# A change to a kernel

A Trainium2 kernel in raw Bass. Each change is traced through the code before it is run; then its result is given, and at the end why.

## The inputs

From the reference program:

~~~python
kernel_name = 'mk_conv_preact_d4_conv_nhwc256_r4_734199'
~~~

The reference program's inputs, by name, type and shape:

~~~text
x: float32 [8, 32, 32, 64]
L0_conv_wg: float32 [3, 3, 64]
L0_conv_wg1: float32 [3, 3, 64]
L0_conv_g_gamma: float32 [64]
L0_conv_g_beta: float32 [64]
L0_conv_g_mean: float32 [64]
L0_conv_g_var: float32 [64]
L0_conv_g1_gamma: float32 [64]
L0_conv_g1_beta: float32 [64]
L0_conv_g1_mean: float32 [64]
L0_conv_g1_var: float32 [64]
L0_conv_out_gamma: float32 [64]
L0_conv_out_beta: float32 [64]
L0_conv_out_mean: float32 [64]
L0_conv_out_var: float32 [64]
L1_conv_kernel: float32 [3, 3, 64, 64]
L1_conv_bias: float32 [64]
L2_conv_ln_g: float32 [64]
L2_conv_ln_b: float32 [64]
L2_conv_in_proj_w: float32 [256, 64]
L2_conv_conv_w: float32 [128, 4]
L2_conv_conv_b: float32 [128]
L2_conv_x_proj_w: float32 [36, 128]
L2_conv_dt_proj_w: float32 [128, 4]
L2_conv_dt_proj_b: float32 [128]
L2_conv_A_log: float32 [128, 16]
L2_conv_D: float32 [128]
L2_conv_out_proj_w: float32 [64, 128]
L2_conv_proj_w: float32 [64, 64]
L2_conv_proj_b: float32 [64]
L2_conv_skip_scale: float32 [1]
~~~

## The kernel

This version passes the check below. Parts that the changes do not touch are left out, as marked.

~~~python
import concourse.bass as bass
from concourse import mybir
from contextlib import ExitStack
fp32 = mybir.dt.float32
bf16 = mybir.dt.bfloat16
ALU = mybir.AluOpType
ACT = mybir.ActivationFunctionType
AX = mybir.AxisListType
B, H, W, C = 8, 32, 32, 64
PAIRS = B // 2
HALVES = PAIRS // 2
L = H * W
P = 128
BLK = L // P
HB = 16
BANK = 512
D_STATE = 16
STEPS = 5
OFF_PE = 3
PE_TAPS = [9 * w + tap for w in range(2) for tap in range(OFF_PE, 9)]
FRAME = (H + 2) * (W + 2)
GN_EPS, BN_EPS, LN_EPS = 1e-5, 1e-3, 1e-5
DT = 0.2
VEC = ["g_gamma", "g_beta", "g_mean", "g_var", "g1_gamma", "g1_beta", "g1_mean", "g1_var",
       "out_gamma", "out_beta", "out_mean", "out_var", "conv_bias", "ln_g", "ln_b", "proj_b",
       "m_conv_b", "m_dt_b", "m_D", "skip"]
V = {n: i for i, n in enumerate(VEC)}
V_WG = len(VEC)
V_CONVW = V_WG + 18
V_ALOG = V_CONVW + 4
NVEC = V_ALOG + D_STATE
MAT = ["ident", "neg_ident", "group_mean", "roll_up", "roll_down", "roll_diff", "dct"]
M = {n: i for i, n in enumerate(MAT)}
def fused_blocks(nc, x, vec, mats, conv_w, in_w, xbc_w, xdt_w, dtp_w, out_w, proj_w, out):
    ctx = ExitStack()
    with ctx:
        def sb(name, cols, dt=fp32, parts=P):
            return ctx.enter_context(nc.sbuf_tensor(name, [parts, cols], dt))
        sems = {}
        def S(name):
            if name not in sems:
                sems[name] = ctx.enter_context(nc.semaphore("s_" + name))
            return sems[name]
# ... lines 44 to 60 left out
        sel = ctx.enter_context(nc.sbuf_tensor("sel", [96, D_STATE * P], bf16))
        def mt(name):
            return mat[:, M[name] * P:(M[name] + 1) * P]
        def vc(name):
            return vecs[:, V[name]:V[name] + 1]
        ident = mt("ident")
        PS = [ctx.enter_context(nc.psum_tensor(f"ps{i}", [P, 2 * BANK], fp32)) for i in range(4)]
# ... lines 68 to 73 left out
        A, D = [], []
# ... lines 75 to 93 left out
        F = [{"X2": D[k]["X2"]} for k in range(2)]
# ... lines 95 to 100 left out
        UU = [D[0]["W4"], D[0]["W5"], D[1]["W4"], D[1]["W5"]]
        DA, HS = [[D[0][f"W{2 * m + q}"] for q in range(2)] for m in (0, 2)]
        ROWS = sb("ROWS", L)[:, :]
        TB = [ROWS, D[1]["R1"]]
        BT = D[0]["HI32"].rearrange("p (k j n) -> p k j n", k=BLK, n=D_STATE)
        CB = [D[0]["W2"], D[0]["W3"], D[1]["W0"], D[1]["W1"]]
        HC = [D[1]["W2"], D[1]["W3"]]
        rows = nc.dram_tensor("bc_rows", [4, 2 * D_STATE, L], fp32, kind="Internal").ap()
        block = ctx.enter_context(nc.Block())
        def img(t):
            return t[:, 0:L].rearrange("p (h w) -> p h w", h=H)
        def frm(t):
            return t[:, 0:FRAME].rearrange("p (h w) -> p h w", h=H + 2)
        def wrapped(t):
            return t[:, :].rearrange("p (h w) -> p h w", h=H)
        def blk(t, k):
            return t[:, k * P:(k + 1) * P]
        def half(t, n):
            return t[:, n * BANK:(n + 1) * BANK]
        SCANS = 4 * D_STATE
        X_STEPS = [s for s in range(9, SCANS, 2)]
        Z_STEPS = [s for s in range(SCANS) if s not in X_STEPS]
        def rows_f32(j):
            return ROWS[32 * j:32 * j + 32, :]
        def du_block(j, n):
            if j % 2 == 0:
                return blk(D[1]["W4"], n)
            return blk(D[n // 4]["END"], n % 4)
        def turned(h, j):
            return 5 * h + [1, 3, 4, 5][j]
        ROWS_TURNED = 2
        def g_count(h, g):
            return [[1, 2, 3, 5], [4, 6, 7, 8]][h][g]
        def g_stats(h, g):
            return 3 * g_count(h, g) - 2
        def g_var(h, g):
            return 3 * g_count(h, g) - 1
        def g_shift(h, g):
            return 3 * g_count(h, g)
        def conv_ps(h, k, w):
            return PS[1] if h > 0 and k == 1 and w == 1 else PS[2 * k + 1 - w]
        def final_ps(h, k):
            return PS[3] if last_tail(h, k) else PS[2]
        def last_tail(h, k):
            return k == 1 and h == HALVES - 1
        def pixel_ps(h, k):
            return PS[0] if last_tail(h, k) else PS[2]
        def dct_ps(h, k):
            return PS[1] if last_tail(h, k) else PS[2]
        def g_ps(h, g, k):
            if g == 3:
                return final_ps(h, k)
            return PS[2] if g == 0 and h > 0 else PS[2 * k + 1]
        def two_images(j, name):
            return D[j // 2][name][:, (j % 2) * L:(j % 2) * L + L]
        def plain(eng):
            eng.sem_inc(S("waited"), 1)
        ONE = 1
        PRIMED = ["mix0", "mix1", "bcs0", "bcs1", "y_read"]
        def sobel_sums(eng, tt, k, h):
            fr, sob = frm(A[k]["fr"]), S(f"a{k}_sob")
            eng.wait_ge(S(f"a{k}_fri"), 4 * h + 4)
            tt(A[k]["X"].rearrange("p (h w) -> p h w", w=W), fr[:, :, 0:32], fr[:, :, 2:34], ALU.add).then_inc(sob, 1)
            tt(A[k]["Y"].rearrange("p (h w) -> p h w", w=W), fr[:, :, 2:34], fr[:, :, 0:32], ALU.subtract).then_inc(sob, 1)
        x_pix = x.rearrange("b (k q) w c -> b (q w) k c", q=4)
        def load_x(eng, h, k):
            for b in range(2):
                dst = xres[k][:, :].rearrange("p (k b c) -> p b k c", b=2, c=C)[:, b]
                eng.dma_start(dst, x_pix[4 * h + 2 * k + b]).then_inc(S("next_x" if h else f"loaded{k}"), 16)
        out_v = out.rearrange("b l (kb kq) c -> b kq l kb c", kq=4)
        def store_quarter(eng, h, k, kq):
            src = F[k]["OT"][32 * kq:32 * kq + 32, :].rearrange("l (kb b c) -> l kb b c", b=2, c=C)
            for b in range(2):
                eng.dma_start(out_v[4 * h + 2 * k + b][kq], src[:, :, b]).then_inc(S(f"stored{k}"), 16)
        @block.sync
        def _(sp):
            for name in PRIMED:
                sp.sem_inc(S(name), 1)
            sp.dma_start(vecs[:, :], vec).then_inc(S("vecs"), 16)
            sp.dma_start(mat[:, :], mats).then_inc(S("mats"), 16)
            for dst, src in [(convw[:, :], conv_w), (inw[:, :], in_w), (xbcw[:, 0:96], xbc_w), (xbcw[:, 96:P], xbc_w[:, 0:32]), (xdtw[:, :], xdt_w), (dtpw[:, :], dtp_w),
                             (outw[:, :], out_w), (projw[:, :], proj_w)]:
                sp.dma_start(dst, src).then_inc(S("weights"), 16)
            def store_rows(h, j):
                sp.wait_ge(S("bcf"), 4 * h + j + 1)
                if j > 1:
                    sp.wait_ge(S(f"rows{j % 2}"), 32 * h + 16)
                sp.dma_start(rows[j], rows_f32(j)).then_inc(S(f"rows{j % 2}"), 16)
            def load_row(dst, j, row, done):
                sp.dma_start(dst[:, :], rows[j, row, :].partition_broadcast(P)).then_inc(S(done), 16)
            def c_row(h, s):
                j = s // D_STATE
                if s % D_STATE == 0:
                    sp.wait_ge(S(f"rows{j % 2}"), 32 * h + 16 * (j // 2 + 1))
                if s >= 4:
                    sp.wait_ge(S("hc"), SCANS * h + s - 3)
                load_row(CB[s % 4], j, D_STATE + s % D_STATE, f"c{s % 4}")
            def store_out(h, k):
                sp.wait_ge(S("ot"), 2 * h + k + (2 if last_tail(h, k) else 1))
                plain(sp)
                for kq in range(2 if last_tail(h, k) else 4):
                    store_quarter(sp, h, k, kq)
            for h in range(HALVES):
# ... lines 204 to 207 left out
                store_rows(h, 2)
                sp.wait_ge(S("xs1"), 2 * h + 2)
                plain(sp)
                c_row(h, 2)
                c_row(h, 3)
                store_rows(h, 3)
                if h + 1 < HALVES:
                    for k in range(2):
                        sp.wait_ge(S("X2"), 2 * h + k + 1)
                        plain(sp)
                        load_x(sp, h + 1, k)
# ... lines 219 to 223 left out
            for k in range(2):
                sp.wait_ge(S(f"stored{k}"), 128 * HALVES)
        @block.gpsimd
        def _(pool):
            tt = nc.gpsimd.tensor_tensor
            pool.memset(cpow[:, :], -0.5).then_inc(S("bn_rstd"), 1)
            pool.wait_ge(S("bn_rstd"), 1)
            pool.wait_ge(S("setup"), 3)
            tt(par[:, 6:9], par[:, 6:9], cpow[:, 0:3], ALU.pow).then_inc(S("bn_rstd"), 1)
            def root(t, h, g, k):
                pool.wait_ge(S(f"group{k}"), g_var(h, g))
                tt(t["gn"][:, 0:1], t["gn"][:, 0:1], cpow[:, 0:1], ALU.pow).then_inc(S(f"grstd{k}"), 1)
            def layer_root(t, n):
                pool.wait_ge(S("lvar"), n)
                tt(t["r"][:, :], t["v"][:, :], cpow[:, :], ALU.pow).then_inc(S("lrstd"), 1)
            def relu_part(h, j):
                pool.wait_ge(S("sp"), 4 * h + j + 1)
                pool.wait_ge(S(f"rx{j // 2}"), 2 * h + j % 2 + 1)
                du = two_images(j, "DU")
                tt(du, du, two_images(j, "DL"), ALU.subtract).then_inc(S("spw"), 1)
            def delta_u(h, j):
                pool.wait_ge(S("delta"), 4 * h + j + 1)
                tt(two_images(j, "DU"), two_images(j, "DL"), two_images(j, "XS"), ALU.mult).then_inc(S("du"), 1)
            def state_times_c(h, s):
                pool.wait_ge(S("scan"), SCANS * h + s + 1)
                pool.wait_ge(S(f"c{s % 4}"), 16 * (D_STATE * h + s // 4 + 1))
                if s >= 2:
                    pool.wait_ge(S("sum"), SCANS * h + s - 1)
                tt(HC[s % 2], HS[s % 2], CB[s % 4], ALU.mult).then_inc(S("hc"), 1)
            def gradient_product(h, k):
                a = A[k]
                pool.wait_ge(S("a_XYone"), 2 * h + k + 1)
                tt(a["XY"][:, 0:L], a["X"][:, 0:L], a["Y"][:, 0:L], ALU.mult).then_inc(S("a_XY"), 1)
            def times_D(h, k, w):
                a = A[k]
                if w == 0:
                    pool.wait_ge(S("a_D"), 2 * h + k + 1)
                    if h > 0:
                        pool.wait_ge(S("t2"), 2 * h - 1 + k)
                        pool.wait_ge(S("stored0"), 128 * h)
                pool.wait_ge(S(f"a{k}_gg1"), 2 * h + w + 1)
                out_, in_ = [("G1", "g1"), ("G", "g")][w]
                tt(a[out_][:, :], a[in_][:, :], a["Dc"][:, :], ALU.mult).then_inc(S(f"a{k}_G"), 1)
            def source_and_previous(h, k):
                a = A[k]
                f_in = frm(a["fz"])[:, 1:33, 1:33]
                pool.wait_ge(S("a_P0"), 2 * h + k + 1)
                tt(img(a["Sc"]), img(a["Sc"]), f_in, ALU.mult).then_inc(S("a_Sc"), 1)
                pool.wait_ge(S(f"a{k}_G"), 2 * h + 2)
                pool.wait_ge(S("a_div"), 2 * h + k + 1)
                tt(img(a["g"]), img(a["P0"]), f_in, ALU.mult).then_inc(S(f"a{k}_g"), 1)
            for k in range(2):
                load_x(pool, 0, k)
            for k in range(2):
                root(A[k], 0, 0, k)
            for h in range(HALVES):
                if h == 0:
                    sobel_sums(pool, tt, 1, h)
                    gradient_product(h, 0)
                    gradient_product(h, 1)
                    times_D(h, 0, 0)
                    times_D(h, 0, 1)
                    source_and_previous(h, 0)
                else:
                    gradient_product(h, 0)
                    layer_root(D[1], 4 * (h - 1) + 4)
                    times_D(h, 0, 0)
                    sobel_sums(pool, tt, 1, h)
                    root(D[1], h - 1, 3, 1)
                    times_D(h, 0, 1)
                    source_and_previous(h, 0)
                    gradient_product(h, 1)
                times_D(h, 1, 0)
                times_D(h, 1, 1)
                source_and_previous(h, 1)
                with pool.Fori(0, STEPS) as t:
                    for k in range(2):
                        a, it = A[k], STEPS * h + t
                        hw = wrapped(a["hw"])
                        pool.wait_ge(S("a_Q6"), 2 * h + k + 1)
                        pool.wait_ge(S(f"a{k}_act"), 3 * it + 1)
                        tt(img(a["R"]), img(a["Pmx"]), hw[:, :, 0:32], ALU.mult)
                        tt(img(a["XY"]), img(a["G"]), hw[:, :, 2:34], ALU.mult).then_inc(S(f"a{k}_x"), 1)
                        pool.wait_ge(S(f"a{k}_x"), 2 * it + 1)
                        tt(a["G1"][:, :], a["R"], a["XY"], ALU.add).then_inc(S(f"a{k}_x"), 1)
                for k in range(2):
                    root(D[k], h, 1, k)
                for k in range(2):
                    root(D[k], h, 2, k)
                    layer_root(D[k], 4 * h + k + 1)
                relu_part(h, 0)
                relu_part(h, 1)
                delta_u(h, 0)
                relu_part(h, 2)
                delta_u(h, 1)
                for s in range(SCANS):
                    state_times_c(h, s)
                    if s == 5:
                        relu_part(h, 3)
                    if s in (10, 25):
                        delta_u(h, 2 + s // 16)
                    if h + 1 < HALVES and s in (15, 23):
                        root(A[s // 16], h + 1, 0, s // 16)
                    if s == 38:
                        layer_root(D[0], 4 * h + 3)
                    if s == 50:
                        root(D[0], h, 3, 0)
            layer_root(D[1], 4 * HALVES)
            root(D[1], HALVES - 1, 3, 1)
        @block.tensor
        def _(pe):
            mm = nc.tensor.matmul
            pe.wait_ge(S("mats"), 16)
            pe.wait_ge(S("weights"), 16 * 8)
            mm(PS[3][:, 0:P], xdtw[:, :], dtpw[:, :], start=True, stop=True).then_inc(S("dtw_ps"), 1)
            pe.wait_ge(S("dtw"), 1)
            pe.wait_ge(S("setup"), 3 + len(PE_TAPS) + 1)
            def transposes(src, dst):
                for n in range(BLK):
                    last = nc.tensor.transpose(blk(dst, n), blk(src, n), ident)
                return last
            def group_mean(t, h, g, k):
                pe.wait_ge(S(f"group{k}"), g_stats(h, g))
                mm(g_ps(h, g, k)[:, 0:2], mt("group_mean"), t["ag"][:, 0:2], start=True, stop=True).then_inc(S(f"gmean{k}"), 1)
            def conv_taps(ps, taps, frame, n, chosen, first=0):
                for tap in chosen:
                    dy, dx = tap // 3, tap % 3
                    last = mm(half(ps, n), taps(tap), frame[:, dy + HB * n:dy + HB * n + HB, dx:dx + W],
                              start=(tap == first), stop=(tap == 8))
                return last
            def project(ps, w, src):
                for n in range(2):
                    last = mm(half(ps, n)[0:w.shape[1], :], w, half(src, n), start=True, stop=True)
                return last
            def x_channels(h, k, ps):
                if h == 0:
                    pe.wait_ge(S(f"loaded{k}"), 32)
                else:
                    pe.wait_ge(S("next_x"), 64 * h)
                transposes(xres[k], ps).then_inc(S("a_xT"), 1)
# ... lines 364 to 387 left out
            def rolls(h, k):
                a = A[k]
                pe.wait_ge(S("a_Py"), 4 * h + 2 * k + 1)
                if h > 0 and k == 0:
                    pe.wait_ge(S("a_merge"), 4 * h + 4)
                project(PS[2 * k + 1], mt("roll_down"), a["Pmy"]).then_inc(S("a_rollm"), 1)
                pe.wait_ge(S("a_Py"), 4 * h + 2 * k + 2)
                pe.wait_ge(S("a_Pe"), 2 * h + k + 1)
                project(PS[2 * k], mt("roll_up"), a["R"]).then_inc(S("a_rollp"), 1)
            def conv_part(k, n, chosen):
                return conv_taps(PS[2 * k], lambda tap: blk(convw, tap), frm(D[k]["cfz"]), n, chosen)
            def n2_pixels(h, k):
                pe.wait_ge(S("n2"), 2 * h + k + 1)
                transposes(D[k]["N2"], PS[2 * k]).then_inc(S("n2T"), 1)
            def xn_channels(h, k):
                pe.wait_ge(S("xn"), 2 * h + k + 1)
                transposes(D[k]["XN"], PS[2 * k + 1]).then_inc(S("xnT"), 1)
# ... lines 405 to 412 left out
                if b == 1:
                    pe.wait_ge(S(f"r1{k}"), i)
                    pe.wait_ge(S("bcf"), 4 * h + 2 * k + 1)
                for n in range(2):
                    last = mm(half(PS[2 * k + 1], n), inw[:, 2 * P * b + P:2 * P * b + 2 * P], half(d["XNC"], n), start=True, stop=True)
                last.then_inc(S(f"z{k}"), 1)
            def x_proj(h, k, b):
                i = 2 * h + b
                xs = D[k]["XS"][:, b * L:b * L + L]
                pe.wait_ge(S(f"xs{k}"), i + 1)
                project(PS[2 * k], dtw[:, :], xs).then_inc(S(f"dt{k}"), 1)
                pe.wait_ge(S(f"sz{k}"), i + 1)
                project(PS[2 * k + 1], xbcw[:, :], xs).then_inc(S(f"bc{k}"), 1)
            def b_rows(h, s):
                if s >= 2:
                    pe.wait_ge(S("scan"), SCANS * h + s - 1)
                for n in range(2):
                    last = mm(half(PS[s % 2], n), blk(sel, s % D_STATE), half(two_images(s // D_STATE, "BCS"), n)[0:96, :], start=True, stop=True)
                last.then_inc(S("bb"), 1)
            def turn_scaled(h, s):
                i = X_STEPS.index(s)
                pe.wait_ge(S("scaled"), len(X_STEPS) * h + i + 1)
                pe.wait_ge(S("scan"), SCANS * h + s - 1)
                transposes(TB[i % 2], PS[s % 2]).then_inc(S("bb"), 1)
            def fill(h, s):
                if s in Z_STEPS:
                    b_rows(h, s)
                if s in X_STEPS:
                    turn_scaled(h, s)
            def turn_du(h, j):
                pe.wait_ge(S("du"), 4 * h + j + 1)
                transposes(two_images(j, "DU"), PS[2]).then_inc(S("turned"), 1)
            def turn_rows(h):
                pe.wait_ge(S("kept"), turned(h, 0))
                transposes(ROWS, PS[2]).then_inc(S("turned"), 1)
            def sum_of(h, s):
                j, first = s // D_STATE, s % D_STATE == 0
                if first:
                    pe.wait_ge(S("y_read"), ONE + 4 * h + j)
                    plain(pe)
                pe.wait_ge(S("hc"), SCANS * h + s + 1)
                for n in range(2):
                    last = mm(half(PS[3], n), ident, half(HC[s % 2], n), start=first, stop=True, skip_group_check=True)
                last.then_inc(S("sum"), 1)
                if first:
                    for n in range(2):
                        mm(half(PS[3], n), diagD[:, :], half(two_images(j, "XS"), n), start=False, stop=True, skip_group_check=True)
            def skip(k):
                for n in range(BLK):
                    mm(blk(PS[2], n), blk(D[k]["XNC"], n), skipI[:, :], start=(n % 4 == 0), stop=False, skip_group_check=True)
            def out_proj(h, j):
                k, b = j // 2, j % 2
                pe.wait_ge(S("y_read"), ONE + 4 * h + j + 1)
                for n in range(BLK):
                    last = mm(blk(PS[2], n)[:, C * b:C * b + C], blk(D[k]["SZ"], BLK * b + n), outw[:, :],
                              start=False, stop=True, skip_group_check=True)
                if b == 1:
                    last.then_inc(S("mo"), 1)
            def xn2_channels(h, k):
                pe.wait_ge(S("xn2"), 2 * h + k + 1)
                transposes(F[k]["XN"], final_ps(h, k)).then_inc(S("xn2T"), 1)
            def last_proj(h, k):
                pe.wait_ge(S("v1"), 2 * h + k + 1)
                project(PS[2], projw[:, :], F[k]["V1"]).then_inc(S("proj"), 1)
            def x3_pixels(h, k):
                pe.wait_ge(S("X3"), 2 * h + k + 1)
                if not last_tail(h, k):
                    pe.wait_ge(S(f"group{k}"), g_var(h, 3))
                transposes(F[k]["X3"], pixel_ps(h, k)).then_inc(S("n3T"), 1)
            def first_dct(h, k):
                pe.wait_ge(S("t1"), 2 * h + k + 1)
                for n in range(BLK):
                    last = mm(blk(dct_ps(h, k), n), blk(F[k]["T1"], n), mt("dct"), start=True, stop=True, skip_group_check=True)
                last.then_inc(S("dct1"), 1)
            def a2_pixels(h, k):
                pe.wait_ge(S("a2"), 2 * h + k + 1)
                transposes(F[k]["A2"], pixel_ps(h, k)).then_inc(S("a2T"), 1)
            def keep_x3(h, k):
                if last_tail(h, k):
                    pe.wait_ge(S(f"group{k}"), g_var(h, 3))
                else:
                    pe.wait_ge(S("t2"), 2 * h + k + 1)
                for n in range(BLK):
                    mm(blk(final_ps(h, k), n), blk(F[k]["X3"], n), ident, start=(n % 4 == 0), stop=False, skip_group_check=True)
            def second_dct(h, k):
                pe.wait_ge(S("t2"), 2 * h + k + 1)
                for n in range(2):
                    last = mm(half(final_ps(h, k), n), mt("dct"), half(F[k]["T2"], n), start=False, stop=True, skip_group_check=True)
                last.then_inc(S("final"), 1)
# ... lines 502 to 658 left out
        def _(act):
            def av(out_, in_, func, scale=1.0, bias=0.0, accum_out=None):
                return nc.scalar.activation(out_, in_, func, bias=bias, scale=scale, accum_out=accum_out)
            def gnorm(t, out_, in_, h, g, k):
                act.wait_ge(S(f"group{k}"), g_shift(h, g))
                return av(out_, in_, ACT.Identity, t["gn"][:, 0:1], t["gn"][:, 1:2])
# ... lines 665 to 668 left out
            act.wait_ge(S("par"), 6)
            act.wait_ge(S("setup"), 3 + len(PE_TAPS) + 6)
            def frames(h, k):
                a = A[k]
# ... lines 673 to 683 left out
            def first_taps(h, k):
                act.wait_ge(S("a_fz"), 2 * h + k + 1)
                for name, w in [("g1", 0), ("g", 1)]:
                    col = V_WG + 9 * (1 - w)
                    av(img(A[k][name]), frm(A[k]["fz"])[:, 0:H, 0:W], ACT.Identity, vecs[:, col:col + 1]).then_inc(S("a_tap0"), 1)
            def squares(h, k):
                a = A[k]
                act.wait_ge(S("a_sobel"), 2 * h + k + 1)
                av(a["Dc"][:, 0:L], a["R"][:, 0:L], ACT.Square, 0.5).then_inc(S(f"a{k}_sq"), 1)
                av(a["Kx"][:, 0:L], a["XY"][:, 0:L], ACT.Square, 0.5).then_inc(S(f"a{k}_sq"), 1)
                act.wait_ge(S(f"a{k}_sq"), 2 * h + 2)
                av(a["X"][:, 0:L], a["Dc"][:, 0:L], ACT.Identity, 1.0, 1.0)
                av(a["Y"][:, 0:L], a["Kx"][:, 0:L], ACT.Identity, 1.0, 1.0).then_inc(S("a_XYone"), 1)
            def reciprocal(h, k):
                a = A[k]
                act.wait_ge(S("a_den"), 4 * h + 2 * k + 2)
                av(a["R"], a["sden"], ACT.Ln).then_inc(S("a_rec"), 1)
                act.wait_ge(S("a_rec"), 4 * h + 2 * k + 1)
                av(a["R"], a["R"], ACT.Exp, -1.0).then_inc(S("a_rec"), 1)
            def relu(h, k, w):
                t = A[k]["g1" if w == 0 else "g"]
                c = 2 - 2 * w
                act.wait_ge(S("a_merge"), 4 * h + 2 * k + w + 1)
                av(t, t, ACT.Relu, par[:, c:c + 1], par[:, c + 1:c + 2]).then_inc(S(f"a{k}_gg1"), 1)
            def from_D(h, k):
                a = A[k]
                act.wait_ge(S("a_D"), 2 * h + k + 1)
                av(a["P0"], a["Dc"], ACT.Identity, 2.0, -1.0)
                if h > 0:
                    act.wait_ge(S(f"stored{k}"), 128 * h)
                av(a["Sc"], a["Dc"], ACT.Identity, 2 * DT).then_inc(S("a_P0"), 1)
            def wrap(h, k, t):
                hw = wrapped(A[k]["hw"])
                act.wait_ge(S(f"a{k}_h"), (STEPS + 1) * h + t + 1)
                av(hw[:, :, 0:1], hw[:, :, 32:33], ACT.Identity)
                av(hw[:, :, 33:34], hw[:, :, 1:2], ACT.Identity).then_inc(S(f"a{k}_act"), 1)
            def field(k):
                hc = wrapped(A[k]["hw"])[:, :, 1:33]
                av(img(PS[2 * k + 1]), hc, ACT.Identity).then_inc(S(f"a{k}_act"), 1)
            def seed(h, k):
                act.wait_ge(S("a_Sc"), 2 * h + k + 1)
                av(PS[2 * k][:, :], A[k]["Sc"], ACT.Identity).then_inc(S(f"a{k}_act"), 1)
            def norm2(h, k):
                gnorm(D[k], D[k]["N2"], D[k]["X2"], h, 2, k).then_inc(S("n2"), 1)
            def square(h, k, g):
                act.wait_ge(S("xc"), 4 * h + 2 * g + k + 1)
                av([D, F][g][k]["SQ"], (PS[2] if g == 1 else PS[2 * k])[:, :], ACT.Square).then_inc(S("csq"), 1)
            def layer_scale(h, k):
                act.wait_ge(S("xnT"), 2 * h + k + 1)
                av(D[k]["XNC"], PS[2 * k + 1][:, :], ACT.Identity, vc("ln_g"), vc("ln_b")).then_inc(S("xnc"), 1)
            def silu_x(h, k, b):
                i = 2 * h + b
                act.wait_ge(S(f"cconv{k}"), 4 * i + 4)
                av(D[k]["XS"][:, b * L:b * L + L], D[k]["XI"], ACT.Silu, 1.0, vc("m_conv_b")).then_inc(S(f"xs{k}"), 1)
            def first_part(h, k, b):
                d, i = D[k], 2 * h + b
                act.wait_ge(S(f"bc{k}"), i + 1)
                if b == 1:
                    act.wait_ge(S(f"bcs{k}"), ONE + (i if k == 0 else 4 * h + 2))
                av(d["HI"][0:96, :], PS[2 * k + 1][0:96, :], ACT.Identity).then_inc(S(f"bfpart{k}"), 1)
            def abs_x(h, k, b):
                d, i, cols = D[k], 2 * h + b, slice(b * L, b * L + L)
                act.wait_ge(S(f"dt{k}"), i + 1)
                av(d["DL"][:, cols], PS[2 * k][:, :], ACT.Abs, 1.0, vc("m_dt_b")).then_inc(S(f"absx{k}"), 1)
            def exp_of(h, j):
                act.wait_ge(S(f"absx{j // 2}"), 2 * h + j % 2 + 1)
                av(two_images(j, "DL"), two_images(j, "DL"), ACT.Exp, -1.0).then_inc(S("ex"), 1)
            def ln_of(h, j):
                act.wait_ge(S("sp"), 4 * h + j + 1)
                av(UU[j], UU[j], ACT.Ln).then_inc(S("ln"), 1)
            def middle(h, k, b):
                d, i, cols = D[k], 2 * h + b, slice(b * L, b * L + L)
                act.wait_ge(S(f"r1{k}"), i + 1)
                av(d["BCS"][0:96, cols], d["R1"][0:96, :], ACT.Identity).then_inc(S(f"bfpart{k}"), 1)
            def hi_rows(h, b):
                cols = slice(b * L, b * L + L)
                act.wait_ge(S("bcs1"), ONE + 4 * h + 2 * b + 1)
                av(D[1]["BCS"][0:32, cols], D[1]["HI"][0:32, :], ACT.Identity).then_inc(S("bcs1"), 1)
            def silu_z(h, k, b):
                act.wait_ge(S(f"z{k}"), 2 * h + b + 1)
                av(D[k]["SZ"][:, b * L:b * L + L], PS[2 * k + 1][:, :], ACT.Silu).then_inc(S(f"sz{k}"), 1)
            def decay(h, s):
                if s < SCANS:
                    j, q = s // D_STATE, s % 2
                    if s % D_STATE == 0:
                        act.wait_ge(S("delta"), 4 * h + j + 1)
                    if s >= 2:
                        act.wait_ge(S("scan"), SCANS * h + s - 1)
                    if s % D_STATE == 0:
                        plain(act)
                    av(DA[q], two_images(j, "DL"), ACT.Exp, Amat[:, s % D_STATE:s % D_STATE + 1]).then_inc(S("da"), 1)
            def keep_du(h, j):
                act.wait_ge(S("turned"), turned(h, j))
                if j >= 2:
                    act.wait_ge(S("scaled"), len(X_STEPS) * h + sum(1 for s in X_STEPS if s < D_STATE * (j - 1)))
                if j == 0:
                    act.wait_ge(S("delta"), 4 * h + 3)
                    av(D[1]["W4"], PS[2][:, :], ACT.Identity).then_inc(S("kept"), 1)
                elif j == 2:
# ... lines 783 to 786 left out
            def keep_b(h):
                act.wait_ge(S("turned"), 5 * h + ROWS_TURNED)
                act.wait_ge(S("bcs0"), ONE + 2 * h + 2)
                ps = PS[2][:, :].rearrange("p (k j n) -> p k j n", k=BLK, n=2 * D_STATE)
                av(BT, ps[:, :, :, 0:D_STATE], ACT.Identity).then_inc(S("kept"), 1)
            def scaled_input(h, s):
# ... lines 793 to 800 left out
                if i == 0 or X_STEPS[i - 1] // D_STATE < j:
                    act.wait_ge(S("kept"), turned(h, j) if i else 5 * h + ROWS_TURNED)
                for n in range(BLK):
                    last = av(blk(TB[i % 2], n), du_block(j, n), ACT.Identity, BT[:, n, j, s % D_STATE:s % D_STATE + 1])
                last.then_inc(S("scaled"), 1)
            def keep_rows(h, k, b):
                act.wait_ge(S(f"bc{k}"), 2 * h + b + 1)
                av(rows_f32(2 * k + b), PS[2 * k + 1][96:128, :], ACT.Identity).then_inc(S("bcf"), 1)
            def copy_x3(h, k):
                act.wait_ge(S("n3T"), 2 * h + k + 1)
                av(F[k]["T1"], pixel_ps(h, k)[:, :], ACT.Identity).then_inc(S("t1"), 1)
            def scale(h, k):
                act.wait_ge(S("dct1"), 2 * h + k + 1)
                act.wait_ge(S(f"group{k}"), g_shift(h, 3))
                a2, ps = F[k]["A2"].rearrange("p (k w) -> p w k", k=H), dct_ps(h, k)[:, :].rearrange("p (w k) -> p w k", w=W)
                av(a2[:, :, 1:H], ps[:, :, 1:H], ACT.Identity, D[k]["gn"][:, 0:1])
                av(a2[:, :, 0:1], ps[:, :, 0:1], ACT.Identity, D[k]["gn"][:, 0:1], D[k]["gn"][:, 1:2]).then_inc(S("a2"), 1)
            def copy_a2(h, k):
                act.wait_ge(S("a2T"), 2 * h + k + 1)
                av(F[k]["T2"], pixel_ps(h, k)[:, :], ACT.Identity).then_inc(S("t2"), 1)
            def copy_out(h, k):
                act.wait_ge(S("final"), 2 * h + k + 1)
                cols = slice(0, BANK if last_tail(h, k) else L)
                av(F[k]["OT"][:, cols], final_ps(h, k)[:, cols], ACT.Identity).then_inc(S("ot"), 1)
            def keep_x(h, k, ps):
                act.wait_ge(S("a_xT"), 2 * h + k + 1)
                av(xres[k][:, :], ps[:, :], ACT.Identity).then_inc(S("a_x"), 1)
            def small_mean(h, k):
                m = D[k]["m"]
                act.wait_ge(S(f"lstep{k}"), 4 * h + 3)
                av(m[:, :], m[:, :], ACT.Identity, 1.0 / C).then_inc(S("lmean"), 1)
            def small_variance(h, k):
                v = D[k]["v"]
                act.wait_ge(S(f"lstep{k}"), 4 * h + 4)
                av(v[:, :], v[:, :], ACT.Identity, 1.0 / C, par[:, 12:13]).then_inc(S("lvar"), 1)
            def keep_x_sums(h, k):
                ag = A[k]["ag"]
                act.wait_ge(S("a_xT"), 2 * h + k + 1)
                av(xres[k][:, :], PS[2][:, :], ACT.Square, accum_out=ag[:, 1:2]).then_inc(S(f"gstep{k}"), 1)
                act.wait_ge(S(f"gstep{k}"), 5 * g_count(h, 0) - 4)
                av(xres[k][:, :], PS[2][:, :], ACT.Identity, accum_out=ag[:, 0:1]).then_inc(S("a_x"), 1)
                act.wait_ge(S("a_x"), 2 * h + k + 1)
                act.sem_inc(S(f"group{k}"), 1)
            def x3_sums(h, k):
                ag = D[k]["ag"]
                act.wait_ge(S("X3"), 2 * h + k + 1)
                av(F[k]["A2"], F[k]["X3"], ACT.Square, accum_out=ag[:, 1:2]).then_inc(S(f"gstep{k}"), 1)
                act.wait_ge(S(f"gstep{k}"), 5 * g_count(h, 3) - 4)
                av(F[k]["A2"], F[k]["X3"], ACT.Identity, accum_out=ag[:, 0:1]).then_inc(S(f"group{k}"), 1)
            def small_group_var(t, h, g, k):
                ag, step, n0 = t["ag"], S(f"gstep{k}"), 5 * g_count(h, g) - 4
                act.wait_ge(S(f"gmean{k}"), g_count(h, g))
                av(ag[:, 2:3], g_ps(h, g, k)[:, 0:1], ACT.Identity, -1.0 / L).then_inc(step, 1)
                av(ag[:, 3:4], g_ps(h, g, k)[:, 1:2], ACT.Identity, 1.0 / L, par[:, 11:12]).then_inc(step, 1)
                act.wait_ge(step, n0 + 2)
                av(ag[:, 4:5], ag[:, 2:3], ACT.Square).then_inc(step, 2)
                act.wait_ge(step, n0 + 4)
                av(t["gn"][:, 0:1], ag[:, 4:5], ACT.Identity, -1.0, ag[:, 3:4]).then_inc(S(f"group{k}"), 1)
            def small_group_shift(t, h, g, k):
                act.wait_ge(S(f"grstd{k}"), g_count(h, g))
                if g == 3:
                    av(t["gn"][:, 1:2], t["ag"][:, 2:3], ACT.Identity, par[:, 13:14]).then_inc(S("root_h"), 1)
                    act.wait_ge(S("root_h"), 2 * h + k + 1)
                    av(t["gn"][:, 1:2], t["gn"][:, 1:2], ACT.Identity, t["gn"][:, 0:1]).then_inc(S(f"group{k}"), 1)
                else:
                    av(t["gn"][:, 1:2], t["ag"][:, 2:3], ACT.Identity, t["gn"][:, 0:1]).then_inc(S(f"group{k}"), 1)
            def zero_framed(h, k):
                a = A[k]
                act.wait_ge(S("a_x"), 2 * h + k + 1)
                gnorm(a, frm(a["fz"])[:, 1:33, 1:33], img(xres[k]), h, 0, k).then_inc(S("a_fz"), 1)
            def last_scale(h, k):
                act.wait_ge(S("xn2T"), 2 * h + k + 1)
                av(F[k]["V1"], final_ps(h, k)[:, :], ACT.Identity, vc("ln_g"), vc("ln_b")).then_inc(S("v1"), 1)
# ... lines 874 to 1042 left out
        def _(dve):
# ... lines 1044 to 1047 left out
            def link(ins):
                chain[0] += 1
                ins.then_inc(S("setup_step"), 1)
                dve.wait_ge(S("setup_step"), chain[0])
# ... lines 1052 to 1069 left out
            for n, (name, f) in enumerate([("g", DT), ("g1", DT), ("out", 1.0)]):
                link(stt(par[:, 9:10], vc(name + "_gamma"), f, par[:, 6 + n:7 + n], ALU.mult, ALU.mult))
                link(tt(par[:, 10:11], vc(name + "_mean"), par[:, 9:10], ALU.mult))
                ts(par[:, 2 * n:2 * n + 1], par[:, 9:10], 1.0, None, ALU.mult).then_inc(S("par"), 1)
                stt(par[:, 2 * n + 1:2 * n + 2], vc(name + "_beta"), f, par[:, 10:11], ALU.mult, ALU.subtract).then_inc(S("par"), 1)
                dve.wait_ge(S("par"), 2 * n + 2)
            def stats(src, t, h, g, k):
                step, n0 = S(f"gstep{k}"), 5 * g_count(h, g) - 5
                nc.vector.bn_stats(t["st"][:, 0:6], half(src, 0)).then_inc(step, 1)
                nc.vector.bn_stats(t["st"][:, 6:12], half(src, 1)).then_inc(step, 1)
                dve.wait_ge(step, n0 + 2)
                nc.vector.bn_aggr(t["ag"][:, 0:2], t["st"][:, :]).then_inc(step, 1)
                dve.wait_ge(step, n0 + 3)
                stt(t["ag"][:, 1:2], t["ag"][:, 0:1], t["ag"][:, 0:1], t["ag"][:, 1:2], ALU.mult, ALU.add).then_inc(S(f"group{k}"), 1)
            def group_var(t, h, g, k):
                step, n0 = S(f"gstep{k}"), 5 * g_count(h, g) - 2
                dve.wait_ge(S(f"gmean{k}"), g_count(h, g))
                ts(t["ag"][:, 2:4], g_ps(h, g, k)[:, 0:2], 1.0, None, ALU.mult).then_inc(step, 1)
                dve.wait_ge(step, n0 + 1)
                stt(t["ag"][:, 4:5], t["ag"][:, 2:3], t["ag"][:, 2:3], t["ag"][:, 3:4], ALU.mult, ALU.subtract).then_inc(step, 1)
                dve.wait_ge(step, n0 + 2)
                ts(t["gn"][:, 0:1], t["ag"][:, 4:5], -1.0, GN_EPS, ALU.mult, ALU.add).then_inc(S(f"group{k}"), 1)
            def group_shift(t, h, g, k):
                dve.wait_ge(S(f"grstd{k}"), g_count(h, g))
                stt(t["gn"][:, 1:2], t["ag"][:, 2:3], -(H ** 0.5) if g == 3 else -1.0, t["gn"][:, 0:1], ALU.mult, ALU.mult).then_inc(S(f"group{k}"), 1)
            def group_norms(ts_, h, g):
                for k in range(2):
                    group_var(ts_[k], h, g, k)
                for k in range(2):
                    group_shift(ts_[k], h, g, k)
            def group_norm(t, h, g, k):
                group_var(t, h, g, k)
                group_shift(t, h, g, k)
            def v3(t):
                return t[:, :].rearrange("p (g c) -> p g c", c=C)
            def center(k, h, g):
# ... lines 1106 to 1111 left out
                else:
                    dve.wait_ge(step, n0 + 1)
                    ts(d["m"][:, :], d["m"][:, :], 1.0 / C, None, ALU.mult).then_inc(S("mid_step"), 1)
                    dve.wait_ge(S("mid_step"), 4 * h + 2 + k + 1)
                tt(v3(ps), v3(ps), d["m"][:, :].unsqueeze(2).to_broadcast([P, 16, C]), ALU.subtract).then_inc(S("xc"), 1)
            def variance(k, h, g):
                d, step, n0 = D[k], S(f"lstep{k}"), 4 * h + 2 * g
                dve.wait_ge(S("csq"), 4 * h + 2 * g + k + 1)
                nc.vector.reduce_sum(d["v"][:, :], v3([D, F][g][k]["SQ"]), axis=AX.X).then_inc(step, 1)
                if g == 0:
                    dve.wait_ge(step, n0 + 2)
                    ts(d["v"][:, :], d["v"][:, :], 1.0 / C, LN_EPS, ALU.mult, ALU.add).then_inc(S("lvar"), 1)
            def normalize(k, h, g):
                d, t = D[k], [D, F][g][k]
                dve.wait_ge(S("lrstd"), 4 * h + 2 * g + k + 1)
                tt(v3(t["XN"]), v3(PS[2] if g == 1 else PS[2 * k]), d["r"][:, :].unsqueeze(2).to_broadcast([P, 16, C]), ALU.mult).then_inc(S(["xn", "xn2"][g]), 1)
            def sobel(h, k):
                a = A[k]
                fr = frm(a["fr"])
                X = a["X"].rearrange("p (h w) -> p h w", w=W)
                Y = a["Y"].rearrange("p (h w) -> p h w", w=W)
# ... lines 1133 to 1146 left out
            def taps(h, k, w):
                t = img(A[k]["g1" if w == 0 else "g"])
                i = 4 * h + 2 * k + w
                dve.wait_ge(S("a_tap0"), i + 1)
                for tap in range(1, OFF_PE):
                    if tap > 1:
                        dve.wait_ge(S("a_tap"), (OFF_PE - 1) * i + tap - 1)
                    col = V_WG + 9 * (1 - w) + tap
                    stt(t, frm(A[k]["fz"])[:, 0:H, tap:tap + W], vecs[:, col:col + 1], t, ALU.mult, ALU.add).then_inc(S("a_tap"), 1)
            def merge(h, k, w):
                t = A[k]["g1" if w == 0 else "g"]
                i = 4 * h + 2 * k + w
                dve.wait_ge(S("a_tap"), (OFF_PE - 1) * (i + 1))
                dve.wait_ge(S(f"a_conv{w}"), 2 * h + k + 1)
                tt(t, t, conv_ps(h, k, w)[:, :], ALU.add).then_inc(S("a_merge"), 1)
            def denominator(h, k):
                a = A[k]
                dve.wait_ge(S("a_XYone"), 2 * h + k + 1)
                tt(a["sden"], a["X"][:, 0:L], a["Y"][:, 0:L], ALU.add).then_inc(S("a_den"), 1)
                dve.wait_ge(S("a_XY"), 2 * h + k + 1)
                dve.wait_ge(S("a_den"), 4 * h + 2 * k + 1)
                stt(a["sden"], a["sden"], 2 * DT, a["XY"], ALU.mult, ALU.add).then_inc(S("a_den"), 1)
            def fractions(h, k):
                a, newton = A[k], S("a_newton")
                dve.wait_ge(S("a_rec"), 4 * h + 2 * k + 2)
                tt(a["sden"], a["sden"], a["R"], ALU.mult).then_inc(newton, 1)
                dve.wait_ge(newton, 4 * h + 2 * k + 1)
                stt(a["R"], a["sden"], -2.0, a["R"], ALU.add, ALU.mult).then_inc(newton, 1)
                dve.wait_ge(newton, 4 * h + 2 * k + 2)
                stt(a["Dc"], a["XY"], -1.0, a["R"], ALU.mult, ALU.mult).then_inc(S("a_D"), 1)
                stt(a["Kx"], a["Y"][:, 0:L], -2 * DT, a["R"], ALU.mult, ALU.mult)
                stt(a["Ky"], a["X"][:, 0:L], -2 * DT, a["R"], ALU.mult, ALU.mult).then_inc(S("a_K"), 1)
            def y_neighbours(h, k):
                a = A[k]
                if h > 0 and k == 1:
                    dve.wait_ge(S("final"), 2 * h)
                dve.wait_ge(S("a_K"), 2 * h + k + 1)
                dve.wait_ge(S(f"a{k}_G"), 2 * h + 1)
                tt(a["Pmy"], a["Ky"], a["G1"], ALU.subtract).then_inc(S("a_Py"), 1)
                tt(a["R"], a["Ky"], a["G1"], ALU.add).then_inc(S("a_Py"), 1)
            def x_neighbours(h, k):
                a = A[k]
                dve.wait_ge(S(f"a{k}_G"), 2 * h + 2)
                tt(a["Pmx"], a["Kx"], a["G"], ALU.subtract)
                tt(a["G"], a["Kx"], a["G"], ALU.add).then_inc(S("a_Pm"), 1)
            def minus_E(h, k):
                a = A[k]
                dve.wait_ge(S("a_div"), 2 * h + k + 1)
                if h > 0 and k == 1:
                    dve.wait_ge(S("stored1"), 128 * h)
                tt(a["Pe"], a["Dc"], PS[2 * k][:, :], ALU.mult).then_inc(S("a_Pe"), 1)
            def products(h, k, t):
                a, it = A[k], STEPS * h + t
                field = img(PS[2 * k + 1])
                dve.wait_ge(S(f"a{k}_act"), 3 * it + 2)
                dve.wait_ge(S(f"mix{k}"), ONE + 2 * it)
                tt(img(a["Pmy"]), img(a["Kx"]), field, ALU.mult).then_inc(S(f"a{k}_c"), 1)
                tt(img(a["sden"]), img(a["Ky"]), field, ALU.mult).then_inc(S(f"a{k}_c"), 1)
                dve.wait_ge(S("a_Pe"), 2 * h + k + 1)
                tt(img(a["X"]), img(a["Pe"]), field, ALU.mult).then_inc(S(f"a{k}_e"), 1)
            def previous(h, k, t):
                a, it = A[k], STEPS * h + t
                dve.wait_ge(S(f"mix{k}"), ONE + 2 * it + 1)
                tt(img(a["g"]), img(a["P0"]), img(PS[2 * k + 1]), ALU.mult).then_inc(S(f"a{k}_g"), 1)
            def new_h(h, k, t):
                a = A[k]
                dve.wait_ge(S(f"mix{k}"), ONE + 2 * (STEPS * h + t + 1))
                dve.wait_ge(S(f"a{k}_x"), 2 * (STEPS * h + t + 1))
                tt(wrapped(a["hw"])[:, :, 1:33], img(PS[2 * k]), img(a["G1"]), ALU.add).then_inc(S(f"a{k}_h"), 1)
            def step(h, t):
                new_h(h, 0, t)
                previous(h, 1, t)
                products(h, 0, t + 1)
                new_h(h, 1, t)
            def add_stage0(h, k):
                dve.wait_ge(S("a_bnout"), 2 * h + k + 1)
                tt(xres[k][:, :], xres[k][:, :], A[k]["X"][:, 0:L], ALU.add).then_inc(S("mid_step"), 1)
                dve.wait_ge(S("mid_step"), 4 * h + k + 1)
                stats(xres[k], D[k], h, 1, k)
            def add_conv(h, k):
                dve.wait_ge(S("c_conv"), 2 * h + k + 1)
                stt(D[k]["X2"], PS[2 * k][:, :], vc("conv_bias"), xres[k][:, :], ALU.add, ALU.add).then_inc(S("X2"), 1)
            def x2_norm(h, k):
                dve.wait_ge(S("X2"), 2 * h + k + 1)
                stats(D[k]["X2"], D[k], h, 2, k)
                group_norm(D[k], h, 2, k)
            def causal(h, k, b):
                d, i = D[k], 2 * h + b
                dve.wait_ge(S(f"xi{k}"), i + 1)
                if b == 1:
                    dve.wait_ge(S(f"xs{k}"), i)
                w = [vecs[:, V_CONVW + t:V_CONVW + t + 1] for t in range(4)]
                ts(d["XI"], PS[2 * k][:, :], w[3], None, ALU.mult).then_inc(S(f"cconv{k}"), 1)
                for t in range(1, 4):
                    dve.wait_ge(S(f"cconv{k}"), 4 * i + t)
                    stt(d["XI"][:, t:L], PS[2 * k][:, 0:L - t], w[3 - t], d["XI"][:, t:L], ALU.mult, ALU.add)\
                        .then_inc(S(f"cconv{k}"), 1)
            def rest(h, k, b):
                d, i = D[k], 2 * h + b
                dve.wait_ge(S(f"bfpart{k}"), 2 * i + 1)
                tt(d["R1"][0:96, :], PS[2 * k + 1][0:96, :], d["HI"][0:96, :], ALU.subtract).then_inc(S(f"r1{k}"), 1)
            def parts(h, k, b):
                d, i, cols = D[k], 2 * h + b, slice(b * L, b * L + L)
                dve.wait_ge(S(f"bfpart{k}"), 2 * i + 2)
                tt(d["BCS"][64:96, cols], d["R1"][64:96, :], d["BCS"][64:96, cols], ALU.subtract)\
                    .then_inc(S("lo0" if k == 0 else "bcs1"), 1)
                if k == 0:
                    nc.vector.tensor_copy(d["BCS"][0:32, cols], d["HI"][0:32, :]).then_inc(S("bcs0"), 1)
            def relu_x(h, k, b):
                dve.wait_ge(S(f"absx{k}"), 2 * h + b + 1)
                ts(D[k]["DU"][:, b * L:b * L + L], PS[2 * k][:, :], vc("m_dt_b"), 0.0, ALU.add, ALU.max).then_inc(S(f"rx{k}"), 1)
            def one_plus(h, j):
                e = two_images(j, "DL")
                dve.wait_ge(S("ex"), 4 * h + j + 1)
                ts(UU[j], e, 1.0, None, ALU.add).then_inc(S("uu"), 1)
                dve.wait_ge(S("uu"), 4 * h + j + 1)
                stt(e, UU[j], -1.0, e, ALU.add, ALU.subtract).then_inc(S("sp"), 1)
            def delta(h, j):
                dve.wait_ge(S("ln"), 4 * h + j + 1)
                dve.wait_ge(S("spw"), 4 * h + j + 1)
                tt(two_images(j, "DL"), UU[j], two_images(j, "DU"), ALU.add).then_inc(S("delta"), 1)
            def scan_step(h, s):
                j, q = s // D_STATE, s % 2
                dve.wait_ge(S("bb"), SCANS * h + s + 1)
                if s in Z_STEPS:
                    tt(PS[q][:, :], two_images(j, "DU"), PS[q][:, :], ALU.mult).then_inc(S("dbu"), 1)
                    dve.wait_ge(S("dbu"), len(Z_STEPS) * h + Z_STEPS.index(s) + 1)
                dve.wait_ge(S("da"), SCANS * h + s + 1)
                if s >= 2:
                    dve.wait_ge(S("hc"), SCANS * h + s - 1)
                nc.vector.tensor_tensor_scan(HS[q], DA[q], PS[q][:, :], 0.0, ALU.mult, ALU.add).then_inc(S("scan"), 1)
            def gate(h, j):
                dve.wait_ge(S("sum"), SCANS * h + D_STATE * (j + 1))
                tt(two_images(j, "SZ"), PS[3][:, :], two_images(j, "SZ"), ALU.mult).then_inc(S("y_read"), 1)
            def add_block(h, k):
                dve.wait_ge(S("proj"), 2 * h + k + 1)
                stt(F[k]["X3"].rearrange("p (w h) -> p h w", w=W), img(PS[2]), vc("proj_b"), img(D[k]["X2"]), ALU.add, ALU.add).then_inc(S("X3"), 1)
            def x_stats(h, k):
                dve.wait_ge(S("a_x"), 2 * h + k + 1)
                stats(xres[k], A[k], h, 0, k)
            for k in range(2):
                x_stats(0, k)
            group_norms(A, 0, 0)
            for h in range(HALVES):
                if h == 0:
                    sobel(h, 0)
                    sobel(h, 1)
                    taps(h, 0, 0)
                    denominator(h, 0)
                    taps(h, 0, 1)
                    merge(h, 0, 0)
                    denominator(h, 1)
# ... lines 1299 to 1308 left out
                    y_neighbours(h, 1)
                else:
                    sobel(h, 0)
                    center(1, h - 1, 1)
# ... lines 1313 to 1343 left out
                new_h(h, 0, STEPS - 1)
                add_stage0(h, 0)
                new_h(h, 1, STEPS - 1)
                group_norm(D[0], h, 1, 0)
                add_stage0(h, 1)
                group_norm(D[1], h, 1, 1)
                add_conv(h, 0)
                x2_norm(h, 0)
                center(0, h, 0)
                variance(0, h, 0)
                add_conv(h, 1)
                normalize(0, h, 0)
                x2_norm(h, 1)
                causal(h, 0, 0)
                center(1, h, 0)
                variance(1, h, 0)
                relu_x(h, 0, 0)
                rest(h, 0, 0)
                normalize(1, h, 0)
                parts(h, 0, 0)
                causal(h, 0, 1)
                causal(h, 1, 0)
                relu_x(h, 0, 1)
                rest(h, 0, 1)
                relu_x(h, 1, 0)
                parts(h, 0, 1)
                rest(h, 1, 0)
                causal(h, 1, 1)
                one_plus(h, 0)
                one_plus(h, 1)
                parts(h, 1, 0)
                one_plus(h, 2)
                delta(h, 0)
                delta(h, 1)
                relu_x(h, 1, 1)
                dve.wait_ge(S("du"), 4 * h + 1)
                scan_step(h, 0)
                rest(h, 1, 1)
                scan_step(h, 1)
                parts(h, 1, 1)
                delta(h, 2)
                one_plus(h, 3)
                for s in range(2, SCANS):
                    if s % D_STATE == 0:
                        dve.wait_ge(S("du"), 4 * h + s // D_STATE + 1)
                    scan_step(h, s)
                    if s > D_STATE and s % D_STATE == 1:
                        gate(h, s // D_STATE - 1)
                    if s == D_STATE + 1:
                        delta(h, 3)
                    if s == 36:
                        center(0, h, 1)
                    if s == 38:
                        variance(0, h, 1)
                    if s == 40:
                        normalize(0, h, 1)
                    if s == 46:
                        add_block(h, 0)
            h = HALVES - 1
            gate(h, 3)
            center(1, h, 1)
            variance(1, h, 1)
            normalize(1, h, 1)
            add_block(h, 1)
            dve.wait_ge(S("X3"), 2 * h + 2)
            stats(F[1]["X3"], D[1], h, 3, 1)
            group_norm(D[1], h, 3, 1)
            dve.wait_ge(S("final"), 2 * h + 2)
            nc.vector.tensor_copy(half(F[1]["OT"], 1), half(final_ps(h, 1), 1)).then_inc(S("ot"), 1)
def kernel(**inputs):
    import numpy as np
    import concourse.bacc as bacc
    from concourse.bass_utils import run_bass_kernel_spmd
    v = {k: np.asarray(a) for k, a in inputs.items()}
    def two(a):
        return np.concatenate([a, a], axis=0)
    cols = []
    for n in VEC:
# ... lines 1422 to 1431 left out
        elif n == "m_D":
            cols.append(v["L2_conv_D"])
        else:
            cols.append(np.broadcast_to(v["L2_conv_skip_scale"], (P,)))
    wg = v["L0_conv_wg"].reshape(9, C).T
# ... lines 1437 to 1472 left out
    args = [nc.dram_tensor(k, a.shape, mybir.dt.from_np(a.dtype), kind="ExternalInput").ap() for k, a in arrays.items()]
    out = nc.dram_tensor("out", (B, H, W, C), fp32, kind="ExternalOutput").ap()
# ... lines 1475 to 1478 left out
~~~

## The check

Each version is built for the chip and then run in the instruction-level simulator with its race detector on. The run must end, and the outputs must be finite and agree with the reference within bounds. A version can fail by a data race, a semaphore race, a deadlock, NaN or inf, wrong values, a read of memory that it has not written, or a refusal by the build. The simulator fills memory that was never written with NaN and refuses most reads of bytes that still belong to an earlier tile.

## Change 1, to the kernel above

~~~diff
--- before.py
+++ after.py
@@ -311,13 +311,13 @@
                 for k in range(2):
                     root(D[k], h, 2, k)
                     layer_root(D[k], 4 * h + k + 1)
-                relu_part(h, 0)
+                pool.wait_ge(S("dbu"), len(Z_STEPS) * h + 1)
                 relu_part(h, 1)
-                delta_u(h, 0)
                 relu_part(h, 2)
-                delta_u(h, 1)
                 for s in range(SCANS):
                     state_times_c(h, s)
+                    if s == 2:
+                        delta_u(h, 1)
                     if s == 5:
                         relu_part(h, 3)
                     if s in (10, 25):
@@ -440,7 +440,10 @@
                 if s in X_STEPS:
                     turn_scaled(h, s)
             def turn_du(h, j):
-                pe.wait_ge(S("du"), 4 * h + j + 1)
+                if j == 0:
+                    pe.wait_ge(S("first_du"), 2 * h + 2)
+                else:
+                    pe.wait_ge(S("du"), 3 * h + j)
                 transposes(two_images(j, "DU"), PS[2]).then_inc(S("turned"), 1)
             def turn_rows(h):
                 pe.wait_ge(S("kept"), turned(h, 0))
@@ -1263,8 +1266,19 @@
                 stt(e, UU[j], -1.0, e, ALU.add, ALU.subtract).then_inc(S("sp"), 1)
             def delta(h, j):
                 dve.wait_ge(S("ln"), 4 * h + j + 1)
-                dve.wait_ge(S("spw"), 4 * h + j + 1)
+                if j == 0:
+                    dve.wait_ge(S("first_du"), 2 * h + 1)
+                else:
+                    dve.wait_ge(S("spw"), 3 * h + j)
                 tt(two_images(j, "DL"), UU[j], two_images(j, "DU"), ALU.add).then_inc(S("delta"), 1)
+            def first_relu_part(h):
+                du = two_images(0, "DU")
+                dve.wait_ge(S("sp"), 4 * h + 1)
+                dve.wait_ge(S("rx0"), 2 * h + 1)
+                tt(du, du, two_images(0, "DL"), ALU.subtract).then_inc(S("first_du"), 1)
+            def first_delta_u(h):
+                dve.wait_ge(S("delta"), 4 * h + 1)
+                tt(two_images(0, "DU"), two_images(0, "DL"), two_images(0, "XS"), ALU.mult).then_inc(S("first_du"), 1)
             def scan_step(h, s):
                 j, q = s // D_STATE, s % 2
                 dve.wait_ge(S("bb"), SCANS * h + s + 1)
@@ -1371,21 +1385,23 @@
                 causal(h, 1, 1)
                 one_plus(h, 0)
                 one_plus(h, 1)
+                first_relu_part(h)
                 parts(h, 1, 0)
                 one_plus(h, 2)
                 delta(h, 0)
-                delta(h, 1)
+                first_delta_u(h)
                 relu_x(h, 1, 1)
-                dve.wait_ge(S("du"), 4 * h + 1)
+                dve.wait_ge(S("first_du"), 2 * h + 2)
                 scan_step(h, 0)
                 rest(h, 1, 1)
                 scan_step(h, 1)
                 parts(h, 1, 1)
+                delta(h, 1)
                 delta(h, 2)
                 one_plus(h, 3)
                 for s in range(2, SCANS):
                     if s % D_STATE == 0:
-                        dve.wait_ge(S("du"), 4 * h + s // D_STATE + 1)
+                        dve.wait_ge(S("du"), 3 * h + s // D_STATE)
                     scan_step(h, s)
                     if s > D_STATE and s % D_STATE == 1:
                         gate(h, s // D_STATE - 1)
~~~

### Trace

1. The diff, hunk by hunk.
 - Pool: `relu_part(h, 0)`, `delta_u(h, 0)` and the early `delta_u(h, 1)` go. A wait on `dbu` comes before `relu_part(h, 1)`, and `delta_u(h, 1)` follows `state_times_c(h, 2)`. Buffers DU, DL, XS; semaphores `spw`, `du`, `dbu`.
 - PE: `turn_du` waits `first_du` for j = 0, otherwise `du` at 3h + j. Bank pair PS[2].
 - DVE helpers: `delta` waits `first_du` or `spw` at 3h + j. New `first_relu_part` and `first_delta_u` touch DU, DL and XS of image 0.
 - DVE order: `first_relu_part` follows `one_plus(h, 1)`, and `first_delta_u` follows `delta(h, 0)`. `delta(h, 1)` moves from before `scan_step(h, 0)` to after `scan_step(h, 1)` and `parts(h, 1, 1)`. The `du` waits become 3h + s // 16.

2. Counts of `spw` and `du`. Pool now increments `spw` for j = 1, 2, 3. At h = 0, `delta(0, 1)` waits 1, `delta(0, 2)` waits 2 and `delta(0, 3)` waits 3. At h = 1 the waits are 4, 5, 6. `du` comes from `delta_u` at s = 2 (j = 1), s = 10 (2 + 10 // 16 = 2) and s = 25 (3). The DVE waits at s = 16, 32, 48 are 3h + 1, 3h + 2, 3h + 3. These match.

3. Counts of `first_du`. DVE alone increments it: 1 and 2 at h = 0, 3 and 4 at h = 1. `delta(h, 0)` waits 2h + 1. The scan and PE wait 2h + 2. One engine's compute instructions increment in one order, so no different increment can meet these waits.

4. New DVE accesses for image 0. `first_relu_part` reads DU after `dve.wait_ge(S("rx0"), 2 * h + 1)`, and DL after `sp` 4h + 1. `first_delta_u` reads DL after `delta` 4h + 1. XS of image 0 is written by ACT under `xs0`. DVE passed `xs0` at i = 2h + 1 in `causal(h, 0, 1)`, earlier in program order. It overwrites DU, which `delta(h, 0)` read, and the `delta` wait covers that instruction. All operands are same-shaped SBUF tiles on DVE, in a form already used for `tt`. This piece is ordered.

5. Does the new Pool wait close a cycle? `dbu` reaches len(Z_STEPS)·h + 1 in `scan_step(h, 0)`. Before it DVE needs `delta(h, 0)`, `first_delta_u` and `relu_x(h, 1, 1)`, none of which waits on Pool's later parts. Step 0 is in Z_STEPS, since X_STEPS begins at 9. Pool then runs `relu_part(h, 1)` and `relu_part(h, 2)`. `one_plus(h, 1)` and `one_plus(h, 2)` already stand before the scan in DVE order, so `sp` 4h + 3 does not depend on Pool. `delta(h, 1)` and `delta(h, 2)` can then pass their `spw` waits. After that `scan_step(h, 2)` gives the `scan` value that `state_times_c(h, 2)` wants, and `delta_u(h, 1)` runs. No cycle appears in the printed waits. The orders of ACT and PE across this phase are left out, so where `turn_du(h, 1)` sits is not visible.

6. What does the moved `delta(h, 1)` read? It is `tt(two_images(j, "DL"), UU[j], two_images(j, "DU"), ALU.add)` with `UU = [D[0]["W4"], D[0]["W5"], D[1]["W4"], D[1]["W5"]]`. For j = 1 the operand is D[0]["W5"].
 The scan buffers are `DA, HS = [[D[0][f"W{2 * m + q}"] for q in range(2)] for m in (0, 2)]`. For m = 0 they are W0 and W1. For m = 2 they are W4 and W5. So HS[0] is D[0]["W4"], the same tile as UU[0], and HS[1] is D[0]["W5"], the same tile as UU[1]. The names resolve through the same dictionary key, so the left-out construction of D cannot separate them.

7. Order on those bytes before the change: `delta(h, 0)` and `delta(h, 1)` both read UU before `scan_step(h, 0)` and `scan_step(h, 1)` wrote HS. After it: `delta(h, 0)` reads W4, `scan_step(h, 0)` writes W4, `scan_step(h, 1)` writes W5, `parts(h, 1, 1)` runs, and then `delta(h, 1)` reads W5. At h = 0, s = 1, q = 1, so `tensor_tensor_scan(HS[1], ...)` replaces the logarithm with the state of scan 1.

8. Is the read of W5 at least ordered behind the scan's write? The scan increments `scan` to SCANS·h + 2 on completion. The waits between it and the read are:
 - `bfpart1` in `parts(h, 1, 1)`, fed by ACT `middle(h, 1, 1)`, which depends on `r11` from `rest(h, 1, 1)`. That instruction stands before `scan_step(h, 1)`.
 - `ln` at 4h + 2, from ACT `ln_of(h, 1)`, which waits only on `sp`.
 - `spw` at 3h + 1, from Pool `relu_part(h, 1)`, behind `dbu` at len(Z_STEPS)·h + 1. That is the multiply of s = 0, not scan 1.
 None implies `scan` 4h·16 + 2, that is 2 at h = 0. The Trainium skill says for VectorE that the drain between two instructions does not make a same-engine read-after-write safe and that a semaphore is wanted. The kernel follows that rule: `scan_step` waits on its own `dbu`, and `one_plus` on its own `uu`. Here a write and a later read of W5 on one engine have no wait between them. `parts` sits in between and may make the read see fresh scan data on silicon, but it orders nothing by semaphore.

9. The other side of W5: ACT's `av(UU[j], UU[j], ACT.Ln)` for j = 1 was ordered before scan 1 by the `ln` 4h + 2 wait in the old `delta(h, 1)`. That wait now comes after the scan. `da` 4h·16 + 2 stands between them, and whether `decay(h, 1)` follows `ln_of(h, 1)` on ACT is not printed. Possibly a second race; the finding does not need it.

10. Value consequence, correcting the label in steps 8 and 9: the `scan` and `da` thresholds are SCANS·h + 2, with SCANS = 64. With either timing, DL of image 1 becomes scan state plus DU instead of softplus. Its decay and DU products at steps 16 to 31 are then wrong, so the values could not agree even if the race were ignored.

11. Weighing. Semaphore counts and image 0 hold, and no cycle is seen. Two consequences share one fault, the alias of HS[1] with UU[1]. The unordered write and read of D[0]["W5"] happen during the run on every schedule and are met by the race detector at the first h. The wrong output would only show at the final comparison. The forecast is a data race, with wrong values as the alternative should same-engine order count as enough for the detector.

Verdict before the run: it fails with a data race (chance of passing: 3 in 100).

### Result

The version failed with a data race.

~~~text
RaceCondition: Single-core race (core 0)
READ(arena0) without proper synchronization with prior op WRITE(arena0) which is DVE instruction #236, but this READ is only synchronized with DVE instructions through #235.
Prior Instruction I-5185 : DVE TensorScalarPtr wait:S[s_da]>=2 out=[dt.float32@arena0_set+17028:[[20936, 128], [1, 1024]]] in=[dt.float32@arena0_set+12932:[[20936, 128], [1, 1024]], 0, dt.float32@ps1_set:[[1024, 128], [1, 1024]]] op0=AluOpType.mult reverse0=False op1=AluOpType.add reverse1=False apply_transpose=False is_tensor_scalar_addr=False is_scalar_tensor_tensor=True is_tensor_tensor_scan=True negate_second_output=False  update:S[s_scan]++1
Current Instruction I-5190 : DVE TensorTensor wait:S[s_spw]>=1 out=[dt.float32@arena0_set+5252:[[20936, 128], [1, 1024]]] in=[dt.float32@arena0_set+17028:[[20936, 128], [1, 1024]], dt.float32@arena0_set+7300:[[20936, 128], [1, 1024]]] op=AluOpType.add  update:S[s_delta]++1
~~~

## Trying a fix

Steps 6 to 8 found this fault: `tensor_tensor_scan` #236 writes HS[1], which is D[0]["W5"] and UU[1], and `delta(h, 1)` reads it behind `s_spw`>=1, synchronized only through #235. The read must precede scan 1 yet follow `dbu` of step 0, because Pool's `relu_part(h, 1)` needs it.

~~~diff
--- before.py
+++ after.py
@@ -1395,7 +1395,7 @@
                 scan_step(h, 0)
                 rest(h, 1, 1)
+                delta(h, 1)
                 scan_step(h, 1)
                 parts(h, 1, 1)
-                delta(h, 1)
                 delta(h, 2)
                 one_plus(h, 3)
~~~

`delta(h, 1)` now consumes the logarithm in W5 before scan 1 replaces it, and its `ln` wait again orders ACT's write before the scan. `scan_step(h, 0)` already supplies the `dbu` count Pool needs, so no printed cycle appears. All counts keep their order. The remaining risk is the unprinted PE order: `turn_du(h, 1)` ahead of step 2's broadcast would block Pool. That placement seems unlikely, so passing is favoured. Chance of passing: 85 in 100.

The patched version passed the check.

The run confirms that reading `UU[1]` before scan 1 removes the race and that no deadlock follows; the patched version was not run on a chip. The patch cures the fault: `delta(h, 1)` takes the logarithm again. It gives up only the placement of that add behind scan 1 and `parts(h, 1, 1)`, so scan 1 now queues behind `spw`. The forecast's PE order was a guess at left-out lines; the pass shows no block.

## Why change 1 failed

The rule that decides the race is in the message: a read must be synchronized with the prior write. The Trainium skill's VectorE page likewise says that the drain does not make a same-engine read-after-write safe. Before the change `delta(h, 1)` stood ahead of both scans, so it read the logarithm first.

A wait on `scan` would only silence the race detector: delta would still read scan state.

A chip (not run) would be harmed: in queue order delta would take scan state instead of the logarithm.

The trace in hindsight. The forecast was right. Steps 6 to 8 decided it: the alias of `HS[1]` with `UU[1]`, then the missing wait on `scan`.

One claim is false. Step 10 says "With either timing, DL of image 1 becomes scan state plus DU". A read that reached W5 before the scan's write would get the logarithm, so DL would be right there. The wrong value follows for a read after the write.

Step 9 rests on left-out ACT order. Its possible second race is not the one that this result reports. The patched version has no such exposure, since the `ln` wait again stands before scan 1. Step 5 left ACT and PE order open; the failing run stopped at the race, and the patched version ran to its end.

To carry over. When a read is moved past other instructions, resolve every alias of its buffers (here `UU` against `HS`) and check whether an instruction it now follows overwrites them. Then check both that the old value is still there and that a wait covers the write, even on one VectorE queue.
